# First version of a four-layer graph-network megakernel in raw Bass: five engine programs in per-batch loops, hand-counted semaphores, three rotating PSUM work banks

A Trainium2 kernel in raw Bass, reviewed for correctness before it was run.

## The reference

~~~python
import numpy as np
import jax
import jax.numpy as jnp
def _softmax(x, axis=-1):
    return jax.nn.softmax(x, axis=axis)
def _gelu(x):
    return jax.nn.gelu(x, approximate=True)
def _silu(x):
    return jax.nn.silu(x)
def _sigmoid(x):
    return jax.nn.sigmoid(x)
def _layernorm(x, axis=-1, eps=1e-05):
    m = jnp.mean(x, axis=axis, keepdims=True)
    v = jnp.var(x, axis=axis, keepdims=True)
    return (x - m) / jnp.sqrt(v + eps)
def _scatter_add(tgt, idx, src, axis=0):
    return tgt.at[idx].add(src)
def _segment_sum(src, seg, n):
    return jax.ops.segment_sum(src, seg, n)
kernel_name = 'mk_adj_resnorm_d4_adj_r2_a56669'
def setup_inputs(seed: int=0):
    np.random.seed(seed)
    _w = jnp.asarray
    def _rec_inputs():
        import jax
        import jax.numpy as jnp
        _gk = jax.random.key(seed)
        x = -0.0005207 + 1.001 * jax.random.normal(jax.random.fold_in(_gk, 1), (16, 512, 128), jnp.float32)
        _a = jax.random.bernoulli(jax.random.fold_in(_gk, 2), 0.015625, (16, 512, 512))
        _a = jnp.logical_or(_a, jnp.swapaxes(_a, -1, -2))
        _a = jnp.logical_or(_a, jnp.eye(512, dtype=bool))
        adj = _a.astype(jnp.int32)
        return (x, adj)
    x, adj = _rec_inputs()
    def _L0_gnn_setup():
        import jax, jax.numpy as jnp
        import numpy as np
        DIM = 128
        HEADS = 8
        HEAD_DIM = DIM // HEADS
        DFF = 4 * DIM
        EPS = 1e-05
        def _layernorm(x, g, b):
            m = jnp.mean(x, axis=-1, keepdims=True)
            v = jnp.mean(jnp.square(x - m), axis=-1, keepdims=True)
            return (x - m) * jax.lax.rsqrt(v + EPS) * g + b
        key = jax.random.key(seed)
        ks = jax.random.split(key, 12)
        B, N = (8, 512)
        s = 1.0 / np.sqrt(DIM)
        x = jax.random.normal(ks[0], (B, N, DIM), dtype=jnp.float32)
        adj = jax.random.randint(ks[1], (B, N, N), 0, 2, dtype=jnp.int32)
        return {'x': x, 'adj': adj, 'Wqkv': jax.random.normal(ks[2], (3 * DIM, DIM), jnp.float32) * s, 'bqkv': jnp.zeros((3 * DIM,), jnp.float32), 'Wo': jax.random.normal(ks[3], (DIM, DIM), jnp.float32) * s, 'bo': jnp.zeros((DIM,), jnp.float32), 'ln1_g': jnp.ones((DIM,), jnp.float32), 'ln1_b': jnp.zeros((DIM,), jnp.float32), 'W1': jax.random.normal(ks[4], (DFF, DIM), jnp.float32) * s, 'b1': jnp.zeros((DFF,), jnp.float32), 'W2': jax.random.normal(ks[5], (DIM, DFF), jnp.float32) * (1.0 / np.sqrt(DFF)), 'b2': jnp.zeros((DIM,), jnp.float32), 'ln2_g': jnp.ones((DIM,), jnp.float32), 'ln2_b': jnp.zeros((DIM,), jnp.float32)}
    _L0_gnn_all = _L0_gnn_setup()
    _L0_gnn_in = {k: v for k, v in _L0_gnn_all.items() if k in ('Wqkv', 'bqkv', 'Wo', 'bo', 'ln1_g', 'ln1_b', 'W1', 'b1', 'W2', 'b2', 'ln2_g', 'ln2_b')}
    del _L0_gnn_all
    def _L1_gnn_setup():
        import jax, jax.numpy as jnp
        import numpy as np
        B, N, D_IN, D_OUT, R = (8, 1024, 128, 128, 4)
        key = jax.random.key(seed)
        k1, k2, k3, k4 = jax.random.split(key, 4)
        x = jax.random.normal(k1, (B, N, D_IN), dtype=jnp.float32)
        adj = jnp.zeros((1,), dtype=jnp.float32)
        relation = jax.random.randint(k2, (B, N, N), 0, R + 1, dtype=jnp.int32)
        weight = jax.random.normal(k3, (R, D_IN, D_OUT), dtype=jnp.float32) * 0.05
        bias = jax.random.normal(k4, (D_OUT,), dtype=jnp.float32) * 0.05
        return {'x': x, 'adj': adj, 'relation': relation, 'weight': weight, 'bias': bias}
    _L1_gnn_all = _L1_gnn_setup()
    _L1_gnn_in = {k: v for k, v in _L1_gnn_all.items() if k in ('adj', 'weight', 'bias')}
    del _L1_gnn_all
    def _L2_gnn_setup():
        import jax, jax.numpy as jnp
        import numpy as np
        NEG_INF = -9000000000000000.0
        ALPHA = 0.2
        key = jax.random.key(seed)
        k1, k2, k3, k4 = jax.random.split(key, 4)
        B, N, Fin, Fout = (8, 1024, 128, 128)
        h = jax.random.normal(k1, (B, N, Fin), dtype=jnp.float32)
        adj = jax.random.randint(k2, (B, N, N), 0, 2, dtype=jnp.int32)
        W = jax.random.normal(k3, (Fin, Fout), dtype=jnp.float32) * 0.05
        a = jax.random.normal(k4, (2 * Fout, 1), dtype=jnp.float32) * 0.05
        return {'h': h, 'adj': adj, 'W': W, 'a': a}
    _L2_gnn_all = _L2_gnn_setup()
    _L2_gnn_in = {k: v for k, v in _L2_gnn_all.items() if k in ('W', 'a')}
    del _L2_gnn_all
    def _L3_gnn_setup():
        import jax, jax.numpy as jnp
        import numpy as np
        B, N, C_IN, H, C_OUT = (8, 512, 128, 4, 128)
        C = C_OUT // H
        ALPHA = 0.2
        NEG_INF = -9000000000000000.0
        key = jax.random.key(seed)
        k1, k2, k3, k4, k5 = jax.random.split(key, 5)
        node_feats = jax.random.normal(k1, (B, N, C_IN), dtype=jnp.float32)
        adj_matrix = jax.random.randint(k2, (B, N, N), 0, 2, dtype=jnp.int32)
        eye = jnp.eye(N, dtype=jnp.int32)[None]
        adj_matrix = jnp.maximum(adj_matrix, eye)
        def xavier(k, shape, fan_in, fan_out, gain=1.414):
            lim = gain * np.sqrt(6.0 / (fan_in + fan_out))
            return jax.random.uniform(k, shape, jnp.float32, -lim, lim)
        W = xavier(k3, (C_OUT, C_IN), C_IN, C_OUT)
        b = jnp.zeros((C_OUT,), dtype=jnp.float32)
        a = xavier(k4, (H, 2 * C), 2 * C, H)
        return {'node_feats': node_feats, 'adj_matrix': adj_matrix, 'W': W, 'b': b, 'a': a}
    _L3_gnn_all = _L3_gnn_setup()
    _L3_gnn_in = {k: v for k, v in _L3_gnn_all.items() if k in ('W', 'b', 'a')}
    del _L3_gnn_all
    return {'x': x, 'adj': adj, 'L0_gnn_Wqkv': _L0_gnn_in['Wqkv'], 'L0_gnn_bqkv': _L0_gnn_in['bqkv'], 'L0_gnn_Wo': _L0_gnn_in['Wo'], 'L0_gnn_bo': _L0_gnn_in['bo'], 'L0_gnn_ln1_g': _L0_gnn_in['ln1_g'], 'L0_gnn_ln1_b': _L0_gnn_in['ln1_b'], 'L0_gnn_W1': _L0_gnn_in['W1'], 'L0_gnn_b1': _L0_gnn_in['b1'], 'L0_gnn_W2': _L0_gnn_in['W2'], 'L0_gnn_b2': _L0_gnn_in['b2'], 'L0_gnn_ln2_g': _L0_gnn_in['ln2_g'], 'L0_gnn_ln2_b': _L0_gnn_in['ln2_b'], 'L1_gnn_adj': _L1_gnn_in['adj'], 'L1_gnn_weight': _L1_gnn_in['weight'], 'L1_gnn_bias': _L1_gnn_in['bias'], 'L2_gnn_W': _L2_gnn_in['W'], 'L2_gnn_a': _L2_gnn_in['a'], 'L3_gnn_W': _L3_gnn_in['W'], 'L3_gnn_b': _L3_gnn_in['b'], 'L3_gnn_a': _L3_gnn_in['a']}
def reference(x, adj, L0_gnn_Wqkv, L0_gnn_bqkv, L0_gnn_Wo, L0_gnn_bo, L0_gnn_ln1_g, L0_gnn_ln1_b, L0_gnn_W1, L0_gnn_b1, L0_gnn_W2, L0_gnn_b2, L0_gnn_ln2_g, L0_gnn_ln2_b, L1_gnn_adj, L1_gnn_weight, L1_gnn_bias, L2_gnn_W, L2_gnn_a, L3_gnn_W, L3_gnn_b, L3_gnn_a):
    import jax
    import jax.numpy as jnp
    def _L0_gnn_ref(x, adj, Wqkv, bqkv, Wo, bo, ln1_g, ln1_b, W1, b1, W2, b2, ln2_g, ln2_b):
        import jax, jax.numpy as jnp
        import numpy as np
        DIM = 128
        HEADS = 8
        HEAD_DIM = DIM // HEADS
        DFF = 4 * DIM
        EPS = 1e-05
        def _layernorm(x, g, b):
            m = jnp.mean(x, axis=-1, keepdims=True)
            v = jnp.mean(jnp.square(x - m), axis=-1, keepdims=True)
            return (x - m) * jax.lax.rsqrt(v + EPS) * g + b
        B, N, _ = x.shape
        eye = jnp.eye(N, dtype=bool)[None]
        allowed = (adj > 0) | (jnp.swapaxes(adj, 1, 2) > 0) | eye
        qkv = x @ Wqkv.T + bqkv
        q, k, v = jnp.split(qkv, 3, axis=-1)
        def heads(t):
            return t.reshape(B, N, HEADS, HEAD_DIM).transpose(0, 2, 1, 3)
        q, k, v = (heads(q), heads(k), heads(v))
        scale = 1.0 / np.sqrt(HEAD_DIM)
        scores = jnp.einsum('bhqd,bhkd->bhqk', q * scale, k)
        scores = jnp.where(allowed[:, None], scores, -jnp.inf)
        attn = jax.nn.softmax(scores, axis=-1)
        ctx = jnp.einsum('bhqk,bhkd->bhqd', attn, v)
        ctx = ctx.transpose(0, 2, 1, 3).reshape(B, N, DIM)
        attn_out = ctx @ Wo.T + bo
        x = _layernorm(x + attn_out, ln1_g, ln1_b)
        ff = jax.nn.relu(x @ W1.T + b1) @ W2.T + b2
        x = _layernorm(x + ff, ln2_g, ln2_b)
        return x
    def _L1_gnn_ref(x, adj, relation, weight, bias):
        import jax, jax.numpy as jnp
        import numpy as np
        B, N, D_IN, D_OUT, R = (8, 1024, 128, 128, 4)
        rel_ids = jnp.arange(1, weight.shape[0] + 1, dtype=relation.dtype)
        masks = (relation[None] == rel_ids[:, None, None, None]).astype(x.dtype)
        h = jnp.einsum('rbnm,bmd->rbnd', masks, x)
        y = jnp.einsum('rbnd,rdo->bno', h, weight)
        return y + bias
    def _L2_gnn_ref(h, adj, W, a):
        import jax, jax.numpy as jnp
        import numpy as np
        NEG_INF = -9000000000000000.0
        ALPHA = 0.2
        Fout = W.shape[1]
        Wh = jnp.matmul(h, W)
        a1 = a[:Fout, 0]
        a2 = a[Fout:, 0]
        s1 = jnp.einsum('bnf,f->bn', Wh, a1)
        s2 = jnp.einsum('bnf,f->bn', Wh, a2)
        e = jax.nn.leaky_relu(s1[:, :, None] + s2[:, None, :], negative_slope=ALPHA)
        attn = jnp.where(adj > 0, e, NEG_INF)
        attn = jax.nn.softmax(attn, axis=2)
        h_prime = jnp.matmul(attn, Wh)
        return h_prime
    def _L3_gnn_ref(node_feats, adj_matrix, W, b, a):
        import jax, jax.numpy as jnp
        import numpy as np
        B, N, C_IN, H, C_OUT = (8, 512, 128, 4, 128)
        C = C_OUT // H
        ALPHA = 0.2
        NEG_INF = -9000000000000000.0
        Bb, Nn, _ = node_feats.shape
        Hh, twoC = a.shape
        Cc = twoC // 2
        h = (node_feats @ W.T + b).reshape(Bb, Nn, Hh, Cc)
        a_src, a_dst = (a[:, :Cc], a[:, Cc:])
        l_src = jnp.einsum('bihc,hc->bih', h, a_src)
        l_dst = jnp.einsum('bjhc,hc->bjh', h, a_dst)
        logits = jax.nn.leaky_relu(l_src[:, :, None, :] + l_dst[:, None, :, :], ALPHA)
        logits = jnp.where(adj_matrix[..., None] == 1, logits, NEG_INF)
        probs = jax.nn.softmax(logits, axis=2)
        out = jnp.einsum('bijh,bjhc->bihc', probs, h)
        return out.reshape(Bb, Nn, Hh * Cc)
    x = _layernorm(x + _L0_gnn_ref(x, adj, L0_gnn_Wqkv, L0_gnn_bqkv, L0_gnn_Wo, L0_gnn_bo, L0_gnn_ln1_g, L0_gnn_ln1_b, L0_gnn_W1, L0_gnn_b1, L0_gnn_W2, L0_gnn_b2, L0_gnn_ln2_g, L0_gnn_ln2_b), axis=-1)
    x = _layernorm(x + _L1_gnn_ref(x, L1_gnn_adj, adj, L1_gnn_weight, L1_gnn_bias), axis=-1)
    x = _layernorm(x + _L2_gnn_ref(x, adj, L2_gnn_W, L2_gnn_a), axis=-1)
    x = _layernorm(x + _L3_gnn_ref(x, adj, L3_gnn_W, L3_gnn_b, L3_gnn_a), axis=-1)
    return x
_drawn_inputs = setup_inputs
def setup_inputs(seed=0):
    import zlib
    import numpy as np
    out = dict(_drawn_inputs(seed))
    spreads = {'L0_gnn_bqkv': (0.0, 0.1),
     'L0_gnn_bo': (0.0, 0.1),
     'L0_gnn_ln1_g': (1.0, 0.2),
     'L0_gnn_ln1_b': (0.0, 0.1),
     'L0_gnn_b1': (0.0, 0.1),
     'L0_gnn_b2': (0.0, 0.1),
     'L0_gnn_ln2_g': (1.0, 0.2),
     'L0_gnn_ln2_b': (0.0, 0.1),
     'L3_gnn_b': (0.0, 0.1)}
    factors = {'L1_gnn_bias': 3.024, 'L2_gnn_a': 3.127}
    for name, (base, spread) in spreads.items():
        noise = np.random.default_rng([zlib.crc32(name.encode()), seed]).standard_normal(out[name].shape)
        drawn = base * np.exp(spread * noise) if base else spread * noise
        out[name] = jnp.asarray(drawn.astype(out[name].dtype))
    for name, factor in factors.items():
        out[name] = (out[name] * factor).astype(out[name].dtype)
    return out
~~~

## The kernel

A first version; none has passed the check yet.

The kernel runs four residual graph layers (masked transformer, relational convolution, two graph attentions) for each of 16 batches, with everything resident in SBUF. Sync loads inputs, TensorE projects, transposes and multiplies, ScalarE does exponentials and evacuations, VectorE masks and normalises, and GpSimd raises variances to the power -0.5 and stores. Three PSUM banks rotate through the 30 names in `WORK`, with `uses` and `out_of` turning a name into a semaphore and a count. The Sync queue reloads `xT_s`, the adjacency and `x_s` for each batch once the old contents are free.

~~~python
import numpy as np
import concourse.bass as bass
from concourse import mybir
from contextlib import ExitStack
B, N, D = 16, 512, 128
P = 128
C = N // P
H0, DH = 8, 16
G0 = 2
DFF = 512
F = DFF // P
R = 4
H3, DC = 4, 32
EPS = 1e-5
ALPHA = 0.2
NEG_INF = -9000000000000000.0
NEG_L0 = -1.0e30
BIG = 3.0e38
WORK = (["q0", "q1", "k0", "k1", "v", "ctx0", "ctx1", "ctxT", "wo", "x1T"] + [f"up{f}" for f in range(F)]
        + ["down", "y0T"] + [f"yw{c}" for c in range(C)] + ["rel", "relT", "y1T", "wh", "s2", "pv2", "y2T", "h3",
                                                           "s3", "pv3"])
TILES0 = [(0, h, c) for h in range(H0) for c in range(C)]
TILES2 = [(2, 0, c) for c in range(C)]
TILES3 = [(3, h, c) for h in range(H3) for c in range(C)]
TILES = TILES0 + TILES2 + TILES3
SCORES = TILES0 + [(2, 0)] + [(3, h) for h in range(H3)]
LN = 6
def build(nc, x, xT, adj, adjT, wqT, wkT, wvT, bq, bk, bv, woT, bo, w1T, b1, w2T, b2, ln1g, ln1b, ln2g, ln2b,
          rel_w, rel_b, w2g, w2gT, a2g, w3T, w3, b3c, b3r, a3, out):
    f32, bf16, i32 = mybir.dt.float32, mybir.dt.bfloat16, mybir.dt.int32
    ALU, ACT = mybir.AluOpType, mybir.ActivationFunctionType
    with ExitStack() as ctx:
        def sb(name, shape, dt=f32):
            return ctx.enter_context(nc.sbuf_tensor(name, shape, dt))
        def sem(name):
            return ctx.enter_context(nc.semaphore(name))
        def bank(name, shape=(P, 512)):
            return ctx.enter_context(nc.psum_tensor(name, list(shape), f32))
        wq_s, wk_s = sb("wq_s", [P, G0, P]), sb("wk_s", [P, G0, P])
        bq_s, bk_s = sb("bq_s", [P, G0]), sb("bk_s", [P, G0])
        wv_s, bv_s = sb("wv_s", [P, P]), sb("bv_s", [P, P])
        wo_s, bo_s = sb("wo_s", [P, P]), sb("bo_s", [P, P])
        w1_s, b1_s = sb("w1_s", [P, DFF]), sb("b1_s", [P, F])
        w2_s, b2_s = sb("w2_s", [P, F, P]), sb("b2_s", [P, P])
        ln1g_s, ln1b_s = sb("ln1g_s", [P, P]), sb("ln1b_s", [P, P])
        ln2g_s, ln2b_s = sb("ln2g_s", [P, P]), sb("ln2b_s", [P, P])
        relw_s, relb_s = sb("relw_s", [P, R * P]), sb("relb_s", [P, 1])
        w2g_s, w2gT_s, a2_s = sb("w2g_s", [P, P]), sb("w2gT_s", [P, P]), sb("a2_s", [P, 2])
        w3T_s, w3_s = sb("w3T_s", [P, P]), sb("w3_s", [P, P])
        b3c_s, b3r_s, a3_s = sb("b3c_s", [P, 1]), sb("b3r_s", [P, P]), sb("a3_s", [P, 2 * H3])
        LOADS = [(wq_s, wqT), (wk_s, wkT), (bq_s, bq), (bk_s, bk), (wv_s, wvT), (bv_s, bv), (wo_s, woT), (bo_s, bo),
                 (w1_s, w1T), (b1_s, b1), (w2_s, w2T), (b2_s, b2), (ln1g_s, ln1g), (ln1b_s, ln1b), (ln2g_s, ln2g),
                 (ln2b_s, ln2b), (relw_s, rel_w), (relb_s, rel_b), (w2g_s, w2g), (w2gT_s, w2gT), (a2_s, a2g),
                 (w3T_s, w3T), (w3_s, w3), (b3c_s, b3c), (b3r_s, b3r), (a3_s, a3)]
        ident = sb("ident", [P, P])
        offdiag = sb("offdiag", [P, C, 512], bf16)
        half_neg = sb("half_neg", [P, C])
        b3w = sb("b3w", [P, P])
        wa_s = sb("wa_s", [P, 2 + 2 * H3])
        wd_s = sb("wd_s", [P, 1 + H3, P])
        c3 = sb("c3", [P, 2 * H3])
        c3s = sb("c3s", [P, H3])
        xT_s, x_s = sb("xT_s", [P, 512]), sb("x_s", [P, C, P])
        adj_s, adjT_s = sb("adj_s", [P, C, 512], i32), sb("adjT_s", [P, C, 512], i32)
        bias0, bias2, bias3 = (sb(f"bias{k}", [P, C, 512], bf16) for k in (0, 2, 3))
        relT = sb("relT", [P, R, C, 512], bf16)
        qT, kT = sb("qT", [P, G0, 512]), sb("kT", [P, G0, 512])
        V = sb("V", [P, C * H0, 32])
        masked = sb("masked", [P, 2, 512])
        probs = sb("probs", [P, 2, 512])
        probsT_flat = sb("probsT", [P, 2 * 4 * C * 512])
        probsT = probsT_flat.rearrange("p (u h c i) -> p u h c i", u=2, h=4, c=C)
        leaky = sb("leaky", [P, 2, 512])
        low = sb("low", [P, 2, 512])
        negmax, den, rden = (sb(n, [P, len(TILES)]) for n in ("negmax", "den", "rden"))
        ctx_s = sb("ctx_s", [P, G0, 512])
        rden0 = sb("rden0", [P, G0, C, 4])
        ctxn, ctxnT = sb("ctxn", [P, C, H0, DH]), sb("ctxnT", [P, 512])
        t_s, u_s = sb("t_s", [P, C, P]), sb("u_s", [P, C, P])
        stats, mv = sb("stats", [P, C, 6]), sb("mv", [P, C, 2])
        vare, rstd = sb("vare", [P, C]), sb("rstd", [P, C])
        x1, x1T, hT = sb("x1", [P, C, P]), sb("x1T", [P, 512]), sb("hT", [P, F, 512])
        y0T = y1T = y2T = x1T
        x2 = sb("x2", [P, C, P])
        y0 = sb("y0", [P, C, P])
        yrest = sb("yrest", [P, R * P])
        ysplit = probsT_flat[:, C * 512:C * 512 + C * 3 * R * P // 2].bitcast(bf16)\
            .rearrange("p (c s n) -> p c s n", c=C, s=3)
        adjmax = ysplit[:, :, 0, :]
        relo = pv3_s = ctxnT
        y1 = sb("y1", [P, C, P])
        wh = sb("wh", [P, C, P])
        s_c, s_low = sb("s_c", [P, C, 1 + H3]), sb("s_low", [P, C, 1 + H3])
        y2 = sb("y2", [P, C, P])
        h3 = wh
        y3 = sb("y3", [P, C, P])
        scores = [bank(f"scores_ps{k}") for k in range(2)]
        tr = [bank(f"tr_ps{k}") for k in range(2)]
        acc = bank("acc_ps")
        work = [bank(f"work_ps{k}") for k in range(3)]
        weights_loaded = sem("weights_loaded")
        pool_const, dve_const, prep_ps, prep_sb = (sem(n) for n in ("pool_const", "dve_const", "prep_ps", "prep_sb"))
        xT_loaded, x_loaded, adj_loaded = sem("xT_loaded"), sem("x_loaded"), sem("adj_loaded")
        masks_ready, x_used = sem("masks_ready"), sem("x_used")
        work_done = sem("work_done")
        work_out = [sem(f"work_out{k}") for k in range(3)]
        scores_done = sem("scores_done")
        low_done = sem("low_done")
        masked_done = sem("masked_done")
        exp_done = sem("exp_done")
        turned = sem("turned")
        probsT_act, probsT_dve = sem("probsT_act"), sem("probsT_dve")
        acc_done, acc_out = sem("acc_done"), sem("acc_out")
        ctxn_ready = sem("ctxn_ready")
        ln_var, ln_rstd, ln_out = sem("ln_var"), sem("ln_rstd"), sem("ln_out")
        yhi, ymid, ylo = sem("yhi"), sem("ymid"), sem("ylo")
        stored = sem("stored")
        dve_chain = sem("dve_chain")
        NT, NW = len(TILES), len(WORK)
        def uses(b, name):
            n = WORK.index(name)
            return work_out[n % 3], b * len(range(n % 3, NW, 3)) + n // 3
        def out_of(b, name):
            s, n = uses(b, name)
            return s, n + 1
        def before(b, total, n, slots=2):
            return b * total + max(n - slots + 1, 0)
        block = ctx.enter_context(nc.Block())
        def flat(t):
            return t.rearrange("p c d -> p (c d)")
        def chunks(t):
            return t.rearrange("p (c d) -> p c d", c=C)
        def each_chunk(row):
            return row[:].unsqueeze(1).broadcast_to([P, C, P])
        @block.sync
        def _(sp):
            for dst, src in LOADS:
                sp.dma_start(dst[:], src).then_inc(weights_loaded, 16)
            with sp.Fori(0, B) as b:
                sp.wait_ge(*uses(b, "v"))
                sp.dma_start(xT_s[:], xT[b]).then_inc(xT_loaded, 16)
                sp.wait_ge(masks_ready, b)
                sp.dma_start(adj_s[:], adj[b].rearrange("(c p) j -> p c j", p=P)).then_inc(adj_loaded, 16)
                sp.dma_start(adjT_s[:], adjT[b].rearrange("(c p) j -> p c j", p=P)).then_inc(adj_loaded, 16)
                sp.wait_ge(x_used, b)
                sp.dma_start(x_s[:], x[b].rearrange("(c p) d -> p c d", p=P)).then_inc(x_loaded, 16)
            sp.wait_ge(stored, B * 16)
        @block.gpsimd
        def _(pool):
            nc.gpsimd.memset(ident[:], 0.0).then_inc(pool_const, 1)
            nc.gpsimd.memset(offdiag[:], NEG_L0).then_inc(pool_const, 1)
            nc.gpsimd.memset(half_neg[:], -0.5).then_inc(pool_const, 1)
            pool.wait_ge(pool_const, 3)
            nc.gpsimd.affine_select(out=ident[:], in_=ident[:], compare_op=ALU.not_equal, fill=1.0, base=0,
                                    pattern=[[-1, P]], channel_multiplier=1).then_inc(pool_const, 1)
            nc.gpsimd.affine_select(out=offdiag[:], in_=offdiag[:], compare_op=ALU.not_equal, fill=0.0, base=0,
                                    pattern=[[P, C], [-1, 512]], channel_multiplier=1).then_inc(pool_const, 1)
            pool.wait_ge(pool_const, 5)
            with pool.Fori(0, B) as b:
                for n in range(LN):
                    pool.wait_ge(ln_var, b * LN + n + 1)
                    nc.gpsimd.tensor_tensor(rstd[:], vare[:], half_neg[:], ALU.pow).then_inc(ln_rstd, 1)
                pool.wait_ge(ln_out, b * LN + LN)
                pool.dma_start(out[b].rearrange("(c p) d -> p c d", p=P), y3[:]).then_inc(stored, 16)
        @block.tensor
        def _(pe):
            pe.wait_ge(weights_loaded, 16 * len(LOADS))
            pe.wait_ge(dve_const, 2)
            pe.wait_ge(pool_const, 5)
            nc.tensor.matmul(work[0][:, 0:2], w2gT_s[:], a2_s[:], start=True, stop=True)
            nc.tensor.matmul(work[0][:, 2:2 + 2 * H3], w3_s[:], a3_s[:], start=True, stop=True)
            nc.tensor.matmul(work[0][:, 16:16 + 2 * H3], b3w[:], a3_s[:], start=True, stop=True).then_inc(prep_ps, 1)
            pe.wait_ge(prep_sb, 1)
            with pe.Fori(0, B) as b:
                def begin(name):
                    pe.wait_ge(*uses(b, name))
                    return work[WORK.index(name) % 3]
                def transposes(name, src):
                    w = begin(name)
                    for c in range(C):
                        ins = nc.tensor.transpose(w[:, c * P:(c + 1) * P], src(c), ident[:])
                    ins.then_inc(work_done, 1)
                def project(name, xt, w_s):
                    w = begin(name)
                    for c in range(C):
                        ins = nc.tensor.matmul(w[:, c * P:(c + 1) * P], xt[:, c * P:(c + 1) * P], w_s,
                                               start=True, stop=True)
                    ins.then_inc(work_done, 1)
                def turn(t):
                    pe.wait_ge(exp_done, b * NT + t + 1)
                    pe.wait_ge((probsT_act, probsT_dve)[t % 2], b * (NT // 2) + t // 2)
                    for c in range(C):
                        ins = nc.tensor.transpose(tr[t % 2][:, c * P:(c + 1) * P],
                                                  probs[:, t % 2, c * P:(c + 1) * P], ident[:])
                    ins.then_inc(turned, 1)
                def probsT_full(tiles):
                    pe.wait_ge(probsT_act, b * (NT // 2) + tiles // 2)
                    pe.wait_ge(probsT_dve, b * (NT // 2) + tiles // 2)
                def pv(n, buf, tiles, value):
                    probsT_full(tiles)
                    pe.wait_ge(acc_out, b * 3 + n)
                    for c in range(C):
                        for h in range(4):
                            ins = nc.tensor.matmul(acc[32 * h:32 * h + 32, :], value(c, h), probsT[:, buf, h, c, :],
                                                   start=(c == 0), stop=(c == C - 1), tile_position=(0, 32 * h))
                    ins.then_inc(acc_done, 1)
                pe.wait_ge(xT_loaded, b * 16 + 16)
                for name, w_s, g in (("q0", wq_s, 0), ("q1", wq_s, 1), ("k0", wk_s, 0), ("k1", wk_s, 1)):
                    w = begin(name)
                    nc.tensor.matmul(w[:], w_s[:, g, :], xT_s[:], start=True, stop=True).then_inc(work_done, 1)
                project("v", xT_s, wv_s[:])
                for name in ("q0", "q1", "k0", "k1", "v"):
                    pe.wait_ge(*out_of(b, name))
                n0 = len(TILES0)
                for t in range(n0 + 1):
                    if t < n0:
                        _l, h, c = TILES0[t]
                        g, r = h // 4, 32 * (h % 4)
                        pe.wait_ge(masked_done, before(b, NT, t))
                        nc.tensor.matmul(scores[t % 2][:], qT[r:r + 32, g, c * P:(c + 1) * P], kT[r:r + 32, g, :],
                                         start=True, stop=True).then_inc(scores_done, 1)
                    if t >= 1:
                        turn(t - 1)
                    if t == n0 // 2 + 2:
                        pv(0, 0, n0 // 2, lambda c, h: V[:, c * H0 + h, :])
                pv(1, 1, n0, lambda c, h: V[:, c * H0 + 4 + h, :])
                for g in range(G0):
                    pe.wait_ge(acc_out, b * 3 + g + 1)
                    transposes(f"ctx{g}", lambda c: ctx_s[:, g, c * P:(c + 1) * P])
                pe.wait_ge(*out_of(b, "ctx0"))
                pe.wait_ge(*out_of(b, "ctx1"))
                transposes("ctxT", lambda c: ctxn[:, c, :, :].rearrange("p h d -> p (h d)"))
                pe.wait_ge(*out_of(b, "ctxT"))
                project("wo", ctxnT, wo_s[:])
                pe.wait_ge(ln_out, b * LN + 1)
                transposes("x1T", lambda c: x1[:, c, :])
                pe.wait_ge(*out_of(b, "x1T"))
                for f in range(F):
                    w = begin(f"up{f}")
                    nc.tensor.matmul(w[:], w1_s[:, f * P:(f + 1) * P], x1T[:], start=True, stop=True)\
                        .then_inc(work_done, 1)
                for f in range(F):
                    pe.wait_ge(*out_of(b, f"up{f}"))
                w = begin("down")
                for c in range(C):
                    for f in range(F):
                        ins = nc.tensor.matmul(w[:, c * P:(c + 1) * P], hT[:, f, c * P:(c + 1) * P], w2_s[:, f, :],
                                               start=(f == 0), stop=(f == F - 1))
                ins.then_inc(work_done, 1)
                pe.wait_ge(ln_out, b * LN + 3)
                transposes("y0T", lambda c: y0[:, c, :])
                pe.wait_ge(*out_of(b, "y0T"))
                for c in range(C):
                    w = begin(f"yw{c}")
                    nc.tensor.matmul(w[:], y0T[:, c * P:(c + 1) * P], relw_s[:], start=True, stop=True)\
                        .then_inc(work_done, 1)
                w = begin("rel")
                pe.wait_ge(masks_ready, b + 1)
                for c in range(C):
                    pe.wait_ge(ylo, b * C + c + 1)
                    for part in range(3):
                        for r in range(R):
                            ins = nc.tensor.matmul(w[:], ysplit[:, c, part, r * P:(r + 1) * P], relT[:, r, c, :],
                                                   start=(c == part == r == 0),
                                                   stop=(c == C - 1 and part == 2 and r == R - 1))
                ins.then_inc(work_done, 1)
                pe.wait_ge(*out_of(b, "rel"))
                transposes("relT", lambda c: relo[:, c * P:(c + 1) * P])
                def attend(first, tiles, xt, s_name, wh_name, w_s, s_cols):
                    project(wh_name, xt, w_s)
                    w = begin(s_name)
                    k = s_cols.stop - s_cols.start
                    for c in range(C):
                        ins = nc.tensor.matmul(w[:, c * k:c * k + k], xt[:, c * P:(c + 1) * P], wa_s[:, s_cols],
                                               start=True, stop=True)
                    ins.then_inc(work_done, 1)
                    for t in range(len(tiles) + 1):
                        if t < len(tiles) and t % C == 0:
                            layer, h, _c = tiles[t]
                            n = SCORES.index((layer, h))
                            pe.wait_ge(masked_done, b * NT + max(first + t - C, n0))
                            nc.tensor.matmul(scores[n % 2][:], wd_s[:, n - n0, :], xt[:], start=True,
                                             stop=True).then_inc(scores_done, 1)
                        if t >= 1:
                            turn(first + t - 1)
                pe.wait_ge(ln_out, b * LN + 4)
                transposes("y1T", lambda c: y1[:, c, :])
                pe.wait_ge(*out_of(b, "y1T"))
                attend(n0, TILES2, y1T, "s2", "wh", w2g_s[:], slice(0, 1))
                pe.wait_ge(*out_of(b, "wh"))
                w = begin("pv2")
                probsT_full(n0 + C)
                for c in range(C):
                    for cj in range(C):
                        ins = nc.tensor.matmul(w[:, c * P:(c + 1) * P], probsT[:, 0, 0, cj, c * P:(c + 1) * P],
                                               wh[:, cj, :], start=(cj == 0), stop=(cj == C - 1))
                ins.then_inc(work_done, 1)
                pe.wait_ge(ln_out, b * LN + 5)
                transposes("y2T", lambda c: y2[:, c, :])
                pe.wait_ge(*out_of(b, "y2T"))
                attend(n0 + C, TILES3, y2T, "s3", "h3", w3T_s[:], slice(2, 2 + H3))
                pe.wait_ge(*out_of(b, "h3"))
                pv(2, 1, NT, lambda c, h: h3[:, c, h * DC:(h + 1) * DC])
                pe.wait_ge(acc_out, b * 3 + 3)
                transposes("pv3", lambda c: pv3_s[:, c * P:(c + 1) * P])
        @block.scalar
        def _(act):
            act.wait_ge(weights_loaded, 16 * len(LOADS))
            with act.Fori(0, B) as b:
                def take(name):
                    n = WORK.index(name)
                    act.wait_ge(work_done, b * NW + n + 1)
                    return work[n % 3], work_out[n % 3]
                def copy(name, dst):
                    w, read = take(name)
                    nc.scalar.activation(dst, w[:], ACT.Copy).then_inc(read, 1)
                def exps(t):
                    act.wait_ge(masked_done, b * NT + t + 1)
                    act.wait_ge(turned, before(b, NT, t))
                    nc.scalar.activation(probs[:, t % 2, :], masked[:, t % 2, :], ACT.Exp, bias=negmax[:, t:t + 1],
                                         scale=-1.0, accum_out=den[:, t:t + 1]).then_inc(exp_done, 1)
                def evacuate(t, buf):
                    act.wait_ge(turned, b * NT + t + 1)
                    _l, h, c = TILES[t]
                    nc.scalar.activation(probsT[:, buf, h % 4, :, c * P:(c + 1) * P],
                                         tr[t % 2].rearrange("p (c i) -> p c i", c=C), ACT.Copy)\
                        .then_inc(probsT_act, 1)
                def sums(n, dst):
                    act.wait_ge(acc_done, b * 3 + n + 1)
                    nc.scalar.activation(dst, acc[:], ACT.Copy).then_inc(acc_out, 1)
                for g in range(G0):
                    w, read = take(f"k{g}")
                    nc.scalar.activation(kT[:, g, :], w[:], ACT.Identity, bias=bk_s[:, g:g + 1]).then_inc(read, 1)
                n0 = len(TILES0)
                for t in range(n0 + 1):
                    if t < n0:
                        exps(t)
                    if t >= 1 and (t - 1) % 2 == 0:
                        evacuate(t - 1, (t - 1) // 16)
                    if t == n0 // 2 + 4:
                        sums(0, ctx_s[:, 0, :])
                sums(1, ctx_s[:, 1, :])
                copy("ctxT", ctxnT[:])
                copy("x1T", x1T[:])
                for f in range(F):
                    w, read = take(f"up{f}")
                    nc.scalar.activation(hT[:, f, :], w[:], ACT.Relu, bias=b1_s[:, f:f + 1]).then_inc(read, 1)
                copy("y0T", y0T[:])
                for c in range(C):
                    act.wait_ge(work_done, b * NW + WORK.index(f"yw{c}") + 1)
                    nc.scalar.activation(ysplit[:, c, 0, :], work[WORK.index(f"yw{c}") % 3][:], ACT.Copy)\
                        .then_inc(yhi, 1)
                    act.wait_ge(*out_of(b, f"yw{c}"))
                    nc.scalar.activation(ysplit[:, c, 1, :], yrest[:], ACT.Copy).then_inc(ymid, 1)
                w, read = take("rel")
                nc.scalar.activation(relo[:], w[:], ACT.Identity, bias=relb_s[:]).then_inc(read, 1)
                def attend(first, tiles, k0, buf):
                    def lows(t):
                        layer, h, c = tiles[t]
                        act.wait_ge(scores_done, b * len(SCORES) + SCORES.index((layer, h)) + 1)
                        act.wait_ge(masked_done, b * NT + first + max(t - 1, 0))
                        nc.scalar.activation(low[:, t % 2, :], scores[SCORES.index((layer, h)) % 2][:], ACT.Identity,
                                             bias=s_low[:, c, k0 + h:k0 + h + 1], scale=ALPHA).then_inc(low_done, 1)
                    lows(0)
                    for t in range(len(tiles) + 1):
                        if t + 1 < len(tiles):
                            lows(t + 1)
                        if t < len(tiles):
                            exps(first + t)
                        if t >= 1 and (t - 1) % 2 == 0:
                            evacuate(first + t - 1, buf)
                copy("y1T", y1T[:])
                copy("wh", wh[:])
                act.wait_ge(*out_of(b, "s2"))
                attend(n0, TILES2, 0, 0)
                copy("y2T", y2T[:])
                act.wait_ge(*out_of(b, "s3"))
                attend(n0 + C, TILES3, 1, 1)
                sums(2, pv3_s[:])
        @block.vector
        def _(dve):
            nc.vector.memset(V[:], 1.0).then_inc(dve_const, 1)
            dve.wait_ge(weights_loaded, 16 * len(LOADS))
            nc.vector.tensor_copy(b3w[:], b3c_s[:].broadcast_to([P, P])).then_inc(dve_const, 1)
            dve.wait_ge(prep_ps, 1)
            nc.vector.tensor_copy(wa_s[:], work[0][:, 0:2 + 2 * H3]).then_inc(dve_const, 1)
            nc.vector.tensor_copy(c3[:], work[0][:, 16:16 + 2 * H3]).then_inc(dve_const, 1)
            dve.wait_ge(dve_const, 4)
            nc.vector.tensor_copy(wd_s[:, 0, :], wa_s[:, 1:2].broadcast_to([P, P])).then_inc(dve_const, 1)
            for h in range(H3):
                k = 2 + H3 + h
                nc.vector.tensor_copy(wd_s[:, 1 + h, :], wa_s[:, k:k + 1].broadcast_to([P, P])).then_inc(dve_const, 1)
            nc.vector.tensor_tensor(c3s[:], c3[:, 0:H3], c3[:, H3:2 * H3], ALU.add).then_inc(prep_sb, 1)
            dve.wait_ge(prep_sb, 1)
            dve.wait_ge(pool_const, 5)
            with dve.Fori(0, B) as b:
                nc.vector.sem_clear(dve_chain)
                chain = [0]
                def link(ins):
                    chain[0] += 1
                    ins.then_inc(dve_chain, 1)
                def linked():
                    dve.wait_ge(dve_chain, chain[0])
                def take(name):
                    n = WORK.index(name)
                    dve.wait_ge(work_done, b * NW + n + 1)
                    return work[n % 3], work_out[n % 3]
                def layernorm(n, src, dst, gain=None, shift=None):
                    linked()
                    for c in range(C):
                        link(nc.vector.bn_stats(stats[:, c, :], src[:, c, :]))
                    linked()
                    for c in range(C):
                        link(nc.vector.bn_aggr(mv[:, c, :], stats[:, c, :]))
                    linked()
                    nc.vector.tensor_scalar(vare[:], mv[:, :, 1], EPS, None, ALU.add).then_inc(ln_var, 1)
                    dve.wait_ge(ln_rstd, b * LN + n + 1)
                    if gain is None:
                        for c in range(C):
                            ins = nc.vector.tensor_scalar(dst[:, c, :], src[:, c, :], mv[:, c, 0:1], rstd[:, c:c + 1],
                                                          ALU.subtract, ALU.mult)
                            if c < C - 1:
                                link(ins)
                        ins.then_inc(ln_out, 1)
                    else:
                        for c in range(C):
                            link(nc.vector.tensor_scalar(dst[:, c, :], src[:, c, :], mv[:, c, 0:1], rstd[:, c:c + 1],
                                                         ALU.subtract, ALU.mult))
                        linked()
                        link(nc.vector.tensor_tensor(dst[:], dst[:], each_chunk(gain), ALU.mult))
                        linked()
                        nc.vector.tensor_tensor(dst[:], dst[:], each_chunk(shift), ALU.add).then_inc(ln_out, 1)
                dve.wait_ge(adj_loaded, b * 32 + 32)
                link(nc.vector.tensor_tensor(adjmax, adj_s[:], adjT_s[:], ALU.max))
                link(nc.vector.tensor_scalar(bias2[:], adj_s[:], 0.0, NEG_INF, ALU.is_le, ALU.mult))
                link(nc.vector.tensor_scalar(bias3[:], adj_s[:], 1.0, NEG_INF, ALU.not_equal, ALU.mult))
                for r in range(R):
                    ins = nc.vector.tensor_scalar(relT[:, r, :, :], adjT_s[:], float(r + 1), None, ALU.is_equal)
                    if r < R - 1:
                        link(ins)
                ins.then_inc(masks_ready, 1)
                linked()
                link(nc.vector.scalar_tensor_tensor(bias0[:], adjmax, 0.0, offdiag[:], ALU.is_le, ALU.mult))
                for g in range(G0):
                    w, read = take(f"q{g}")
                    nc.vector.tensor_scalar(qT[:, g, :], w[:], bq_s[:, g:g + 1], float(DH) ** -0.5, ALU.add, ALU.mult)\
                        .then_inc(read, 1)
                w, read = take("v")
                nc.vector.tensor_tensor(V.rearrange("p (c h) k -> p c h k", c=C)[:, :, :, 0:DH],
                                        w.rearrange("p (c h d) -> p c h d", c=C, h=H0),
                                        bv_s.rearrange("p (h d) -> p h d", h=H0).unsqueeze(1)
                                        .broadcast_to([P, C, H0, DH]), ALU.add).then_inc(read, 1)
                linked()
                def mask(t, src, bias):
                    nc.vector.tensor_tensor_reduce(out=masked[:, t % 2, :], in0=src, in1=bias, scale=-1.0, scalar=BIG,
                                                   op0=ALU.add, op1=ALU.min, accum_out=negmax[:, t:t + 1])\
                        .then_inc(masked_done, 1)
                def evacuate(t, buf):
                    dve.wait_ge(turned, b * NT + t + 1)
                    _l, h, c = TILES[t]
                    nc.vector.tensor_copy(probsT[:, buf, h % 4, :, c * P:(c + 1) * P],
                                          tr[t % 2].rearrange("p (c i) -> p c i", c=C)).then_inc(probsT_dve, 1)
                n0 = len(TILES0)
                for t in range(n0 + 2):
                    if t < n0:
                        dve.wait_ge(scores_done, b * len(SCORES) + t + 1)
                        dve.wait_ge(exp_done, before(b, NT, t))
                        mask(t, scores[t % 2][:], bias0[:, TILES0[t][2], :])
                    if t >= 2 and (t - 2) % 2 == 1:
                        evacuate(t - 2, (t - 2) // 16)
                for g in range(G0):
                    w, read = take(f"ctx{g}")
                    w4 = w.rearrange("p (c h k) -> p c h k", c=C, h=4)
                    link(nc.vector.reciprocal(rden0[:, g, :, :], w4[:, :, :, DH]))
                    linked()
                    nc.vector.tensor_tensor(ctxn[:, :, 4 * g:4 * g + 4, :], w4[:, :, :, 0:DH],
                                            rden0[:, g, :, :].unsqueeze(3).broadcast_to([P, C, 4, DH]), ALU.mult)\
                        .then_inc(read, 1)
                w, read = take("wo")
                dve.wait_ge(x_loaded, b * 16 + 16)
                nc.vector.tensor_tensor(flat(t_s), w[:], flat(x_s), ALU.add).then_inc(read, 1)
                dve.wait_ge(*out_of(b, "wo"))
                link(nc.vector.tensor_tensor(u_s[:], t_s[:], each_chunk(bo_s), ALU.add))
                layernorm(0, u_s, x1, ln1g_s, ln1b_s)
                dve.wait_ge(ln_out, b * LN + 1)
                w, read = take("down")
                nc.vector.tensor_tensor(flat(t_s), w[:], flat(x1), ALU.add).then_inc(read, 1)
                dve.wait_ge(*out_of(b, "down"))
                link(nc.vector.tensor_tensor(u_s[:], t_s[:], each_chunk(b2_s), ALU.add))
                layernorm(1, u_s, x2, ln2g_s, ln2b_s)
                dve.wait_ge(ln_out, b * LN + 2)
                nc.vector.tensor_tensor(flat(t_s), flat(x_s), flat(x2), ALU.add).then_inc(x_used, 1)
                dve.wait_ge(x_used, b + 1)
                layernorm(2, t_s, y0)
                for c in range(C):
                    w, read = take(f"yw{c}")
                    dve.wait_ge(yhi, b * C + c + 1)
                    dve.wait_ge(ylo, b * C + c)
                    nc.vector.tensor_tensor(yrest[:], w[:], ysplit[:, c, 0, :], ALU.subtract).then_inc(read, 1)
                    dve.wait_ge(*out_of(b, f"yw{c}"))
                    dve.wait_ge(ymid, b * C + c + 1)
                    nc.vector.tensor_tensor(ysplit[:, c, 2, :], yrest[:], ysplit[:, c, 1, :], ALU.subtract)\
                        .then_inc(ylo, 1)
                w, read = take("relT")
                dve.wait_ge(ln_out, b * LN + 3)
                nc.vector.tensor_tensor(flat(t_s), w[:], flat(y0), ALU.add).then_inc(read, 1)
                dve.wait_ge(*out_of(b, "relT"))
                layernorm(3, t_s, y1)
                def attend(first, tiles, k0, bias, buf):
                    for t in range(len(tiles) + 2):
                        if t < len(tiles):
                            _l, h, c = tiles[t]
                            dve.wait_ge(low_done, b * len(TILES2 + TILES3) + first - n0 + t + 1)
                            dve.wait_ge(exp_done, b * NT + first + max(t - 1, 0))
                            link(nc.vector.scalar_tensor_tensor(
                                leaky[:, t % 2, :], scores[SCORES.index(tiles[t][:2]) % 2][:],
                                s_c[:, c, k0 + h:k0 + h + 1], low[:, t % 2, :], ALU.add, ALU.max))
                            linked()
                            mask(first + t, leaky[:, t % 2, :], bias[:, c, :])
                        if t >= 2 and (t - 2) % 2 == 1:
                            evacuate(first + t - 2, buf)
                w, read = take("s2")
                link(nc.vector.tensor_copy(s_c[:, :, 0], w[:, 0:C]))
                linked()
                nc.vector.tensor_scalar(s_low[:, :, 0], w[:, 0:C], ALPHA, None, ALU.mult).then_inc(read, 1)
                attend(n0, TILES2, 0, bias2, 0)
                dve.wait_ge(exp_done, b * NT + n0 + C)
                link(nc.vector.reciprocal(rden[:, 0:C], den[:, n0:n0 + C]))
                linked()
                w, read = take("pv2")
                dve.wait_ge(ln_out, b * LN + 4)
                for c in range(C):
                    ins = nc.vector.scalar_tensor_tensor(t_s[:, c, :], w[:, c * P:(c + 1) * P], rden[:, c:c + 1],
                                                         y1[:, c, :], ALU.mult, ALU.add)
                    if c < C - 1:
                        link(ins)
                ins.then_inc(read, 1)
                dve.wait_ge(*out_of(b, "pv2"))
                layernorm(4, t_s, y2)
                w, read = take("h3")
                nc.vector.tensor_tensor(h3[:], chunks(w), each_chunk(b3r_s), ALU.add).then_inc(read, 1)
                w, read = take("s3")
                link(nc.vector.tensor_tensor(s_c[:, :, 1:1 + H3], w[:, 0:C * H3].rearrange("p (c h) -> p c h", h=H3),
                                             c3s[:].unsqueeze(1).broadcast_to([P, C, H3]), ALU.add))
                linked()
                nc.vector.tensor_scalar(s_low[:, :, 1:1 + H3], s_c[:, :, 1:1 + H3], ALPHA, None, ALU.mult)\
                    .then_inc(read, 1)
                attend(n0 + C, TILES3, 1, bias3, 1)
                dve.wait_ge(exp_done, b * NT + NT)
                link(nc.vector.reciprocal(rden[:, C:C + C * H3], den[:, n0 + C:NT]))
                linked()
                w, read = take("pv3")
                nc.vector.tensor_tensor(u_s.rearrange("p c (h k) -> p c h k", h=H3),
                                        w.rearrange("p (c h k) -> p c h k", c=C, h=H3),
                                        rden[:, C:C + C * H3].rearrange("p (h c) -> p c h", h=H3)
                                        .unsqueeze(3).broadcast_to([P, C, H3, DC]), ALU.mult).then_inc(read, 1)
                dve.wait_ge(*out_of(b, "pv3"))
                dve.wait_ge(ln_out, b * LN + 5)
                link(nc.vector.tensor_tensor(flat(t_s), flat(u_s), flat(y2), ALU.add))
                dve.wait_ge(stored, b * 16)
                layernorm(5, t_s, y3)
                dve.wait_ge(ln_out, b * LN + LN)
                linked()
def heads_padded(w):
    rows = w.reshape(G0, 4, DH, -1)
    padded = np.zeros((G0, 4, 32, rows.shape[-1]), w.dtype)
    padded[:, :, :DH] = rows
    return padded.reshape(G0, P, -1)
def kernel(**inputs):
    import concourse.bacc as bacc
    from concourse.bass_utils import run_bass_kernel_spmd
    v = {k: np.asarray(a) for k, a in inputs.items()}
    wqkv, bqkv = v["L0_gnn_Wqkv"], v["L0_gnn_bqkv"]
    def rows(a):
        return np.broadcast_to(a, (P, a.size))
    a3 = v["L3_gnn_a"]
    a3_blocks = np.zeros((P, 2 * H3), a3.dtype)
    for h in range(H3):
        a3_blocks[h * DC:(h + 1) * DC, h] = a3[h, :DC]
        a3_blocks[h * DC:(h + 1) * DC, H3 + h] = a3[h, DC:]
    arrays = {
        "x": v["x"], "xT": v["x"].transpose(0, 2, 1), "adj": v["adj"], "adjT": v["adj"].transpose(0, 2, 1),
        "wqT": heads_padded(wqkv[:D]).transpose(2, 0, 1), "wkT": heads_padded(wqkv[D:2 * D]).transpose(2, 0, 1),
        "wvT": wqkv[2 * D:].T, "bq": heads_padded(bqkv[:D, None])[:, :, 0].T,
        "bk": heads_padded(bqkv[D:2 * D, None])[:, :, 0].T, "bv": rows(bqkv[2 * D:]),
        "woT": v["L0_gnn_Wo"].T, "bo": rows(v["L0_gnn_bo"]), "w1T": v["L0_gnn_W1"].T,
        "b1": v["L0_gnn_b1"].reshape(F, P).T, "w2T": v["L0_gnn_W2"].T.reshape(F, P, D).transpose(1, 0, 2),
        "b2": rows(v["L0_gnn_b2"]), "ln1g": rows(v["L0_gnn_ln1_g"]), "ln1b": rows(v["L0_gnn_ln1_b"]),
        "ln2g": rows(v["L0_gnn_ln2_g"]), "ln2b": rows(v["L0_gnn_ln2_b"]),
        "rel_w": v["L1_gnn_weight"].transpose(1, 0, 2).reshape(D, R * D), "rel_b": v["L1_gnn_bias"][:, None],
        "w2g": v["L2_gnn_W"], "w2gT": v["L2_gnn_W"].T, "a2g": v["L2_gnn_a"].reshape(2, D).T,
        "w3T": v["L3_gnn_W"].T, "w3": v["L3_gnn_W"], "b3c": v["L3_gnn_b"][:, None], "b3r": rows(v["L3_gnn_b"]),
        "a3": a3_blocks,
    }
    nc = bacc.Bacc("TRN2", target_bir_lowering=False, num_devices=1)
    data, args = {}, []
    for name, a in arrays.items():
        data[f"{name}_in"] = np.ascontiguousarray(a)
        args.append(nc.dram_tensor(f"{name}_in", a.shape, mybir.dt.from_np(a.dtype), kind="ExternalInput").ap())
    args.append(nc.dram_tensor("out", v["x"].shape, mybir.dt.float32, kind="ExternalOutput").ap())
    build(nc, *args)
    return run_bass_kernel_spmd(nc, [data], core_ids=[0]).results[0]["out"]
~~~

## The check

The check is the build for the chip, then a run in the instruction-level simulator with its race detector on. The run must end, and the outputs must be finite and agree with the reference within bounds. The ways it can end:

A. it passes
B. a data race: two accesses to the same memory (SBUF, PSUM or DRAM) that nothing orders, a PSUM bank conflict among them
C. a semaphore race: a wait that different increments can meet, or an increment or clear that is not ordered with a wait and can change what the wait sees
D. deadlock or hang: instructions wait on each other for ever, whether the build finds the cycle, the simulator stops, or the run times out
E. NaN or inf turns up in an output or on the way
F. wrong values: finite, but they differ from the reference by more than the check allows
G. a read of memory that was never written or still holds another tile's data, or an access out of bounds
H. the build refuses the kernel: no space, an operand or instruction that the hardware rules do not allow, or a check of the builder such as low-precision accumulation
I. the chip stops the program with an error

## The review, before the run

**Greatest risk: the load of `xT_s` on Sync.** The loop opens with `sp.wait_ge(*uses(b, "v"))`, and only then issues `sp.dma_start(xT_s[:], xT[b]).then_inc(xT_loaded, 16)`.

- `WORK.index("v")` is 4, so `uses` returns `work_out[4 % 3]`, which is `work_out[1]`.
- The count is `b * len(range(1, 30, 3)) + 4 // 3`, which is 10b + 1. At b = 0 Sync waits for `work_out[1] >= 1`.
- Bank 1 serves n = 1 (`q1`), 4 (`v`), 7 (`ctxT`) and so on. The first increment of `work_out[1]` in a trip is therefore VectorE's `then_inc(read, 1)` after reading `q1` of that same trip.
- The prologue does not pre-increment it. Its matmuls use `work[0]` and signal `prep_ps`, and VectorE answers on `dve_const` and `prep_sb`.
- TensorE writes `q1` only after `pe.wait_ge(xT_loaded, b * 16 + 16)`, which stands before `q0`. That increment comes from the DMA Sync has not issued.

The cycle is closed: Sync needs `q1` consumed, `q1` needs `xT_loaded`, and `xT_loaded` needs Sync.

The other engines cannot break it:
- VectorE waits for `adj_loaded >= 32`, whose DMAs stand behind the blocked Sync wait.
- ScalarE waits for `work_done >= 3` for `k0`.
- GpSimd waits for `ln_var >= 1`.

`uses(b, "v")` suits TensorE's `begin("v")`, where `q1` of this trip must have left the bank. For reloading `xT_s` the condition is that the previous trip's `v` has finished. That is `out_of(b - 1, "v")`, count 10b - 8; `uses(b, "q1")`, count 10b, is stronger and is 0 on the first trip.

**Prologue, which does run.** The 26 loads share `weights_loaded`, and every wait is for the full 416. `pool_const` reaches 3 before the selects and 5 before TensorE reads `ident`. TensorE waits for `dve_const >= 2` before reading `b3w`. `wa_s` and `c3` are ordered by `prep_ps` and `dve_const >= 4`, and `wd_s` by `prep_sb`. No race precedes the stall.

**Space.** SBUF adds up to about 206,600 bytes per partition, against the roughly 208 KiB that the Trainium skill's SBUF page gives as usable: tight, but it fits. PSUM is 2 + 2 + 1 + 3 = 8 banks. `ysplit` takes 3072 fp32 words, exactly 6144 bf16 values.

**Counts that hold beyond the stall.** `NT` is 52. `probsT_act` and `probsT_dve` each gain 26 per trip, matching `NT // 2`. `SCORES` has 37 entries, and score-bank reuse waits on `masked_done`, which also implies ScalarE's `low` read is over. `acc_out` gains 3 per trip and `low_done` gains 20, matching the waits. `dve_chain` is cleared only after the closing `linked()` of the previous trip.

**Aliases.** `adjmax` and `ysplit` occupy `probsT` buffer 0, heads 1 and 2. Layer 2 uses head 0 and layer 3 uses buffer 1, so they do not meet. `adjmax` is read into `bias0` before any mask of the trip.

**PSUM groups.** `pv` opens four groups in one bank, but in different quadrants, which the skill's PSUM page calls independent. The column groups in `down` and `pv2` close before the next opens.

**Numerics.** `masked` holds the negated score, the min reduction gives minus the maximum, and Exp with `scale=-1.0` restores the sign. `V` is preset to 1.0, so column 16 yields the denominator. The diagonal keeps every row unmasked.

**Remaining build doubt.** `qT[r:r + 32, ...]` starts at partition 96 for some heads with no explicit `tile_position`. The skill's TensorE page allows 0/32/64/96, so a refusal is possible but unlikely.

Least trusted place: `sp.wait_ge(*uses(b, "v"))`. It deadlocks on trip 0 whatever the timing.

A 1%, B 2%, C 2%, D 88%, E 0%, F 1%, G 1%, H 5%, I 0%.

Forecast: D.

## The result

The version deadlocked.

~~~text
DeadlockException: Deadlock detected!
simulate(): machine quiescent with 15 timeline(s) still parked — deadlock:
  core 0 I-1059: parked on SemWait { wait: SyncWait { sync_type: semaphore, id: 110, ant_name: Some("work_done"), wait_mode: sem_ge_reg, wait_value: None, wait_reg: Some("Activation_tmp_1056") }, receive_overhead_ns: 8 }
  core 0 I-1061: parked on DeviceAcquire { device: Engine { engine: Activation, component: WAIT_STAGE }, role: OTHER, parts: DeviceParts { mask: 65535, mode: 0 } }
  core 0 I-126: parked on SemWait { wait: SyncWait { sync_type: semaphore, id: 124, ant_name: Some("ln_var"), wait_mode: sem_ge_reg, wait_value: None, wait_reg: Some("Pool_tmp_123") }, receive_overhead_ns: 35 }
  core 0 I-128: parked on DeviceAcquire { device: Engine { engine: Pool, component: WAIT_STAGE }, role: OTHER, parts: DeviceParts { mask: 65535, mode: 0 } }
  core 0 I-1574: parked on SemWait { wait: SyncWait { sync_type: semaphore, id: 107, ant_name: Some("adj_loaded"), wait_mode: sem_ge_reg, wait_value: None, wait_reg: Some("DVE_tmp_1571") }, receive_overhead_ns: 7 }
  core 0 I-1575: parked on DeviceAcquire { device: Engine { engine: DVE, component: WAIT_STAGE }, role: OTHER, parts: DeviceParts { mask: 65535, mode: 0 } }
  core 0 I-1576: parked on DeviceAcquire { device: Engine { engine: DVE, component: WAIT_STAGE }, role: OTHER, parts: DeviceParts { mask: 65535, mode: 0 } }
  core 0 I-1577: parked on DeviceAcquire { device: Engine { engine: DVE, component: WAIT_STAGE }, role: OTHER, parts: DeviceParts { mask: 65535, mode: 0 } }
  core 0 I-1578: parked on DeviceAcquire { device: Engine { engine: DVE, component: WAIT_STAGE }, role: OTHER, parts: DeviceParts { mask: 65535, mode: 0 } }
  core 0 I-1579: parked on DeviceAcquire { device: Engine { engine: DVE, component: WAIT_STAGE }, role: OTHER, parts: DeviceParts { mask: 65535, mode: 0 } }
  core 0 I-1580: parked on DeviceAcquire { device: Engine { engine: DVE, component: WAIT_STAGE }, role: OTHER, parts: DeviceParts { mask: 65535, mode: 0 } }
  core 0 I-1582: parked on DeviceAcquire { device: Engine { engine: DVE, component: WAIT_STAGE }, role: OTHER, parts: DeviceParts { mask: 65535, mode: 0 } }
  core 0 I-175: parked on SemWait { wait: SyncWait { sync_type: semaphore, id: 105, ant_name: Some("xT_loaded"), wait_mode: sem_ge_reg, wait_value: None, wait_reg: Some("PE_tmp_171") }, receive_overhead_ns: 12 }
  core 0 I-2341: parked on SemWait { wait: SyncWait { sync_type: semaphore, id: 112, ant_name: Some("work_out1"), wait_mode: sem_ge_reg, wait_value: None, wait_reg: Some("SP_tmp_85") }, receive_overhead_ns: 0 }
[cut]
~~~

## The repair

A later version passed the same check. Against the failing version:

~~~diff
--- before.py
+++ after.py
@@ -71,11 +71,13 @@
         probsT_flat = sb("probsT", [P, 2 * 4 * C * 512])
         probsT = probsT_flat.rearrange("p (u h c i) -> p u h c i", u=2, h=4, c=C)
         leaky = sb("leaky", [P, 2, 512])
+        targets = sb("targets", [P, 2, 512])
         low = sb("low", [P, 2, 512])
         negmax, den, rden = (sb(n, [P, len(TILES)]) for n in ("negmax", "den", "rden"))
         ctx_s = sb("ctx_s", [P, G0, 512])
         rden0 = sb("rden0", [P, G0, C, 4])
         ctxn, ctxnT = sb("ctxn", [P, C, H0, DH]), sb("ctxnT", [P, 512])
+        waited = sb("waited", [P, 1])
         t_s, u_s = sb("t_s", [P, C, P]), sb("u_s", [P, C, P])
         stats, mv = sb("stats", [P, C, 6]), sb("mv", [P, C, 2])
         vare, rstd = sb("vare", [P, C]), sb("rstd", [P, C])
@@ -105,6 +107,7 @@
         work_done = sem("work_done")
         work_out = [sem(f"work_out{k}") for k in range(3)]
         scores_done = sem("scores_done")
+        d_copied = sem("d_copied")
         low_done = sem("low_done")
         masked_done = sem("masked_done")
         exp_done = sem("exp_done")
@@ -137,12 +140,11 @@
             for dst, src in LOADS:
                 sp.dma_start(dst[:], src).then_inc(weights_loaded, 16)
             with sp.Fori(0, B) as b:
-                sp.wait_ge(*uses(b, "v"))
-                sp.dma_start(xT_s[:], xT[b]).then_inc(xT_loaded, 16)
                 sp.wait_ge(masks_ready, b)
                 sp.dma_start(adj_s[:], adj[b].rearrange("(c p) j -> p c j", p=P)).then_inc(adj_loaded, 16)
                 sp.dma_start(adjT_s[:], adjT[b].rearrange("(c p) j -> p c j", p=P)).then_inc(adj_loaded, 16)
                 sp.wait_ge(x_used, b)
+                sp.dma_start(xT_s[:], xT[b]).then_inc(xT_loaded, 16)
                 sp.dma_start(x_s[:], x[b].rearrange("(c p) d -> p c d", p=P)).then_inc(x_loaded, 16)
             sp.wait_ge(stored, B * 16)
         @block.gpsimd
@@ -278,7 +280,8 @@
                         if t < len(tiles) and t % C == 0:
                             layer, h, _c = tiles[t]
                             n = SCORES.index((layer, h))
-                            pe.wait_ge(masked_done, b * NT + max(first + t - C, n0))
+                            pe.wait_ge(masked_done, b * NT + n0)
+                            pe.wait_ge(d_copied, b * (1 + H3) + max(n - n0 - 1, 0))
                             nc.tensor.matmul(scores[n % 2][:], wd_s[:, n - n0, :], xt[:], start=True,
                                              stop=True).then_inc(scores_done, 1)
                         if t >= 1:
@@ -357,9 +360,14 @@
                 def attend(first, tiles, k0, buf):
                     def lows(t):
                         layer, h, c = tiles[t]
-                        act.wait_ge(scores_done, b * len(SCORES) + SCORES.index((layer, h)) + 1)
+                        n = SCORES.index((layer, h)) - n0
+                        if c == 0:
+                            act.wait_ge(scores_done, b * len(SCORES) + n0 + n + 1)
+                            act.wait_ge(masked_done, b * NT + n0 + C * max(n - 1, 0))
+                            nc.scalar.activation(targets[:, n % 2, :], scores[n % 2][:], ACT.Copy).then_inc(d_copied, 1)
+                            act.wait_ge(d_copied, b * (1 + H3) + n + 1)
                         act.wait_ge(masked_done, b * NT + first + max(t - 1, 0))
-                        nc.scalar.activation(low[:, t % 2, :], scores[SCORES.index((layer, h)) % 2][:], ACT.Identity,
+                        nc.scalar.activation(low[:, t % 2, :], targets[:, n % 2, :], ACT.Identity,
                                              bias=s_low[:, c, k0 + h:k0 + h + 1], scale=ALPHA).then_inc(low_done, 1)
                     lows(0)
                     for t in range(len(tiles) + 1):
@@ -452,6 +460,8 @@
                                         .broadcast_to([P, C, H0, DH]), ALU.add).then_inc(read, 1)
                 linked()
                 def mask(t, src, bias):
+                    linked()
+                    link(nc.vector.memset(waited[:], 0.0))
                     nc.vector.tensor_tensor_reduce(out=masked[:, t % 2, :], in0=src, in1=bias, scale=-1.0, scalar=BIG,
                                                    op0=ALU.add, op1=ALU.min, accum_out=negmax[:, t:t + 1])\
                         .then_inc(masked_done, 1)
@@ -513,9 +523,8 @@
                             dve.wait_ge(low_done, b * len(TILES2 + TILES3) + first - n0 + t + 1)
                             dve.wait_ge(exp_done, b * NT + first + max(t - 1, 0))
                             link(nc.vector.scalar_tensor_tensor(
-                                leaky[:, t % 2, :], scores[SCORES.index(tiles[t][:2]) % 2][:],
+                                leaky[:, t % 2, :], targets[:, SCORES.index(tiles[t][:2]) % 2, :],
                                 s_c[:, c, k0 + h:k0 + h + 1], low[:, t % 2, :], ALU.add, ALU.max))
-                            linked()
                             mask(first + t, leaky[:, t % 2, :], bias[:, c, :])
                         if t >= 2 and (t - 2) % 2 == 1:
                             evacuate(first + t - 2, buf)
~~~

## Which parts matter

Each of these was run through the same check:

- the repair without its part at lines 455 to 518 (from `nc.vector.tensor_tensor_reduce(out=masked[:, t % 2, :], in0=src, in1=b`) of the failing version: passed the check
- the repair without its part at lines 360 to 362 (from `act.wait_ge(scores_done, b * len(SCORES) + SCORES.index((layer, h)) + `) of the failing version: read memory that it had not written, or went out of bounds ("RuntimeError: Attempt to read data for sbuf tensor targets (id: 55) accessed memory that's uninitialized")
- only the part of the repair at lines 74 to 74 (from `low = sb("low", [P, 2, 512])`) of the failing version: deadlocked, as before
- only the part of the repair at lines 79 to 108 (from `t_s, u_s = sb("t_s", [P, C, P]), sb("u_s", [P, C, P])`) of the failing version: deadlocked, as before
- only the part of the repair at lines 140 to 141 (from `sp.wait_ge(*uses(b, "v"))`) of the failing version: deadlocked, as before
- the repair without its part at lines 140 to 141 (from `sp.wait_ge(*uses(b, "v"))`) of the failing version: deadlocked, as before

## Why

**The fault.** Sync's loop begins with `sp.wait_ge(*uses(b, "v"))` and only then issues `sp.dma_start(xT_s[:], xT[b]).then_inc(xT_loaded, 16)`.

`WORK.index("v")` is 4, so `uses(0, "v")` returns `work_out[1]` with count 0 + 4 // 3 = 1. Bank 1 serves indices 1, 4, 7 and so on. The first increment of that semaphore is therefore VectorE's `then_inc(read, 1)` after it reads `q1` of the same trip. No instruction before the loops increments it.

In code order on trip 0:

- Sync, the waiter, stops at its first loop instruction. The `xT_s` load and both adjacency loads stand after it.
- TensorE must produce `q1`, but `pe.wait_ge(xT_loaded, b * 16 + 16)` stands before the `q0`/`q1` matmuls. It waits for the load Sync has not issued.
- VectorE must consume `q1`, but `dve.wait_ge(adj_loaded, b * 32 + 32)` stands earlier in its trip. That load is also behind Sync.

So Sync waits for the release of `q1`, which needs `xT_s`, which needs Sync. The message shows these waits: Sync on `work_out1`, TensorE on `xT_loaded`, VectorE on `adj_loaded`. ScalarE on `work_done` and GpSimd on `ln_var` are starved downstream. The instructions parked on `WAIT_STAGE` are queued behind these waits. The required values are held in registers and not printed; the count of 1 comes from the code.

The wait would be wrong on every trip. `uses(b, "v")` is 10b + 1, and one trip gives bank 1 ten increments, so it always demands `q1` of the current trip.

**What removes it.** The repair deletes lines 140 to 141 and issues the `xT_s` load after `sp.wait_ge(x_used, b)`. That wait is 0 on trip 0. For trip b it means VectorE of trip b − 1 has passed `down`, which TensorE issues after `q0` to `v`, the only readers of `xT_s`. The adjacency loads no longer stand behind a `work_out` wait. This is a cure: the old contents are still protected, by a wait an earlier trip can satisfy.

**What the runs decide.**

- The repair without its part at lines 140 to 141 deadlocked. The original wait alone is enough to stop the kernel.
- Only that part also deadlocked. By its line numbers it is the deletion alone; the new `dma_start` goes in after line 145. With the deletion alone nothing loads `xT_s`, so TensorE would wait on `xT_loaded` for ever. This is read from the line numbers, because that run's message is not printed.
- The repair without lines 455 to 518 passed. The `linked()` and `waited` memset in `mask`, and VectorE reading `targets` instead of the score bank, are not needed for this check.
- The repair without lines 360 to 362 read uninitialised `targets`. Those lines hold the copy that fills the buffer the repair's VectorE code reads. The failure shows that the repair's parts depend on each other, not that the copy cures the deadlock.
- Adding only `targets`, or only `waited` and `d_copied`, deadlocked as before.

**Not settled.** No run moves the load (deletion plus insertion) and changes nothing else. So it is not shown whether the failing version has a second fault. One candidate is ScalarE's `lows(t + 1)`, which besides `scores_done` waits for the mask of tile t − 1, while VectorE's `leaky` of tile t waits for `low` of tile t and an earlier `exp_done`. Neither waits for the other, so where both tiles belong to one head they read the same score bank and may overlap. The copy to `targets` takes ScalarE's `low` reads off that bank. Whether the check would object without it is not run.

## On a chip

Yes: the kernel would hang, because semaphore waits that only each other's waiters can satisfy never end on hardware either. This rests on the code, and on the Trainium skill's page on debugging hangs, which names unsatisfiable semaphore waits as a cause of kernel-level hangs.

## The review in hindsight

The forecast was right, and so was the mechanism. The deciding step was turning `uses(b, "v")` into numbers, `work_out[1]` at 10b + 1, and then asking which increment of the same trip meets it. Placing TensorE's `xT_loaded` wait before `q1` closed the cycle, and checking VectorE, ScalarE and GpSimd left no way out. The parked waits in the message match that account. The two replacement counts it offered, `out_of(b - 1, "v")` and `uses(b, "q1")`, are not run; the repair used `x_used` instead.

There is one real gap. The review closed the score banks with "score-bank reuse waits on `masked_done`, which also implies ScalarE's `low` read is over". That covers TensorE overwriting a bank, but not ScalarE and VectorE reading one bank together. The waits do not exclude it: within a head, `lows(t + 1)` needs `scores_done` and `first + t` masks, while `leaky` of tile t needs `low_done` for tile t and an earlier `exp_done`. The Trainium skill's PSUM page counts reads against reads as collisions. Whether the check would have objected is not run.

## What to carry to other kernels

When a producer's wait comes from a helper that counts slot reuse, work out the semaphore and count for the first trip and name the instruction that supplies the last increment. If that instruction depends on the load the wait guards, the kernel stops whatever the timing. Guard the reload of a buffer with an event of the previous trip that is ordered after its last reader has finished, and check that trip 0 can pass the wait without that event. Counts that order a bank's writer after its readers say nothing about two engines reading the same quadrants of that bank at once, which the Trainium skill's PSUM page also counts as a collision.
